# Gated feed-forward phases with rounded weights and sliding-window grouped-query attention

A Trainium2 kernel in raw Bass, and a series of changes to it. Each change is traced through the code, then its result is given.

The activations stay in SBUF in `keep.x`, and the feed-forward phase walks them in 8 tiles of 512 tokens with 6 steps of `m` each. In each step the tensor engine multiplies into PSUM banks, the scalar engine applies tanh and takes the high float32r part, the vector engine forms the gated product, and the GpSimd engine takes the low part. When `dram` is given, the phase also loads and rounds the weights, prepares scale and rope tables, and splits the attention weights over buffers that were needed only early. The attention phase goes over 16 batches and 4 key-value groups with a ring of 7 PSUM banks. Explicit semaphores, counted per step, order all engines and DMA queues.

## The inputs

The reference program's inputs, by name, type and shape:

~~~text
L0_attn_x: float32 [16, 256, 256]
L0_attn_Wq: float32 [2048, 256]
L0_attn_Wk: float32 [512, 256]
L0_attn_Wv: float32 [512, 256]
L0_attn_Wo: float32 [256, 2048]
L0_attn_qn_w: float32 [128]
L0_attn_kn_w: float32 [128]
L0_ffn_gate_w: float32 [256, 768]
L0_ffn_up_w: float32 [256, 768]
L0_ffn_down_w: float32 [768, 256]
L0_ffn_gate_scale: float32 [768]
L0_ffn_up_scale: float32 [768]
L0_ffn_down_scale: float32 [256]
~~~

## The kernel

This version passes the check below. Parts that the changes do not touch are left out, as marked.

~~~python
from contextlib import ExitStack
import numpy as np
import concourse.bass as bass
from concourse import mybir
ALU = mybir.AluOpType
ACT = mybir.ActivationFunctionType
F32 = mybir.dt.float32
F32R = mybir.dt.float32r
BF16 = mybir.dt.bfloat16
I32 = mybir.dt.int32
P = 128
BATCH, T, D = 16, 256, 256
HEADS, KV, DH = 16, 4, 128
GROUP = HEADS // KV
WINDOW = 64
I = 768
KC = D // P
M = I // P
SUB = BATCH * T // P
QKV = (HEADS + 2 * KV) * DH
LN_EPS = 1e-5
RMS_EPS = 1e-6
MASKED = -1e30
# ... lines 24 to 26 left out
class Phase:
    def __init__(self, nc, stack, semaphores, prefix):
        self.nc, self.stack, self.semaphores, self.prefix = nc, stack, semaphores, prefix
    def sb(self, name, shape, dt):
        return self.stack.enter_context(self.nc.sbuf_tensor(self.prefix + name, shape, dt))
    def ps(self, name, shape=(P, 512), dt=F32):
        return self.stack.enter_context(self.nc.psum_tensor(self.prefix + name, list(shape), dt))
    def sem(self, name):
        return self.semaphores.enter_context(self.nc.semaphore(self.prefix + name))
def stand(eng):
    eng.nop(nofuse=True)
def product(pe, out, parts, start=True, stop=True):
    for n, (w, x) in enumerate(parts):
        last = pe.matmul(out, w, x, start=start and n == 0, stop=stop and n == len(parts) - 1,
                         skip_group_check=True)
    return last
def three(w_hi, w_lo, x_hi, x_lo):
    return [(w_hi, x_hi), (w_hi, x_lo), (w_lo, x_hi)]
def ffn_phase(nc, semaphores, keep, prefix, dram=None, out_dram=None):
    TILE = 512
    SUBS = TILE // P
    TILES = BATCH * T // TILE
    GU_AHEAD = 3
    SPLIT = 4
    CH = 512
    RAW = 4
    LOW_AT = {1: [3, 3, 4, 4, 5, 5], TILES - 2: [1, 3, 3, 4, 4, 5, 5], TILES - 1: [1, 2, 2, 3, 3, 4, 4]}
    assert sum(len(steps) for steps in LOW_AT.values()) == (KC * QKV + HEADS * D) // CH
    with ExitStack() as stack:
        ph = Phase(nc, stack, semaphores, prefix)
        w8 = ph.sb("w8", [P, M, 3 * D], F32R)
        stats = ph.sb("stats", [P, SUBS, 6], F32)
        mv = ph.sb("mv", [P, SUBS, 2], F32)
        var = ph.sb("var", [P, SUBS], F32)
        rstd = ph.sb("rstd", [P, SUBS], F32)
        nmr = ph.sb("nmr", [P, SUBS], F32)
        power = ph.sb("power", [P, SUBS], F32)
        y = ph.sb("y", [P, SUBS, D], F32)
        yt_hi = ph.sb("yt_hi", [P, 2, KC, TILE], F32R)
        yt_lo = ph.sb("yt_lo", [P, 2, KC, TILE], F32R)
        th = ph.sb("th", [P, 2, TILE], F32)
        gated = ph.sb("gated", [P, 2, TILE], F32)
        h = ph.sb("h", [P, 2, TILE], F32)
        h_hi = ph.sb("h_hi", [P, SPLIT, TILE], F32R)
        h_lo = ph.sb("h_lo", [P, SPLIT, TILE], F32R)
        scaled = ph.sb("scaled", [P, 2, TILE], F32)
        if dram:
            raw = ph.sb("raw", [P, RAW, CH], F32)
            raw_loaded = [ph.sem(f"raw_loaded{k}") for k in range(RAW)]
            raw8, magic, q8, over, raw_scale, down_s, wrow, rope_raw = keep.early
            x_loaded = [ph.sem(f"x_loaded{t}") for t in range(TILES)]
            ffn_loaded = [ph.sem(f"ffn_loaded{m}") for m in range(M)]
            scales_loaded = ph.sem("scales_loaded")
            ident_loaded = ph.sem("ident_loaded")
            rope_loaded = ph.sem("rope_loaded")
            mask_loaded = ph.sem("mask_loaded")
            exponent = ph.sem("exponent")
            magic_ready = ph.sem("magic_ready")
            added = ph.sem("added")
            rounded = ph.sem("rounded")
            scaled_over = ph.sem("scaled_over")
            over_ready = ph.sem("over_ready")
            w8_kept = ph.sem("w8_kept")
            scales_ready = ph.sem("scales_ready")
            one_plus = ph.sem("one_plus")
            rope_ready = ph.sem("rope_ready")
            raw_hi = ph.sem("raw_hi")
            raw_split = ph.sem("raw_split")
        def chunks():
            wqkv = dram["wqkv_t"].rearrange("(k p) n -> p k n", p=P)
            wo = dram["wo_t"].rearrange("(h p) n -> p h n", p=P)
            found = []
            for k in range(KC):
                for c in range(QKV // CH):
                    at = slice(c * CH, (c + 1) * CH)
                    found.append((wqkv[:, k, at], keep.wqkv_hi[:, k, at], keep.wqkv_lo[:, k, at]))
            for c in range(HEADS * D // CH):
                at = slice(c * CH, (c + 1) * CH)
                heads = slice(c * CH // D, (c + 1) * CH // D)
                found.append((wo[:, heads, :], keep.wo_hi[:, at], keep.wo_lo[:, at]))
            return found
        gate = [ph.ps(f"gate{k}") for k in range(2)]
        up = [ph.ps(f"up{k}") for k in range(2)]
# ... lines 110 to 114 left out
        power_set = ph.sem("power_set")
        var_ready = ph.sem("var_ready")
        rstd_ready = ph.sem("rstd_ready")
        mr_ready = ph.sem("mr_ready")
        nmr_ready = ph.sem("nmr_ready")
        y_ready = ph.sem("y_ready")
        turned = ph.sem("turned")
        yt_hi_ready = ph.sem("yt_hi_ready")
        yt_ready = ph.sem("yt_ready")
        gate_ready = ph.sem("gate_ready")
        up_ready = ph.sem("up_ready")
        th_ready = ph.sem("th_ready")
        gate_used = ph.sem("gate_used")
        h_ready = ph.sem("h_ready")
        h_hi_ready = ph.sem("h_hi_ready")
        h_split = ph.sem("h_split")
        down_done = ph.sem("down_done")
        acc_used = ph.sem("acc_used")
        x_done = ph.sem("x_done")
        stored = ph.sem("stored")
        def wait(eng, sem, value):
            if not isinstance(value, int) or value > 0:
                eng.wait_ge(sem, value)
        def h_place(t, parity, m):
            return (parity * M + m) % SPLIT
        def chunks_of_step(t, m):
            if not dram or not isinstance(t, int):
                return []
            before = sum(len(steps) for tile, steps in LOW_AT.items() if tile < t)
            return [before + n for n, at in enumerate(LOW_AT.get(t, [])) if at == m]
        def pairs(eng, tile):
            tile(0, 0, 0, 2)
            tile(1, 1, 1, 2)
            with eng.Fori(1, TILES // 2 - 1) as pair:
                tile(2 * pair, 0, 2, 2)
                tile(2 * pair + 1, 1, 2, 2)
            tile(TILES - 2, 0, 2, 1)
            tile(TILES - 1, 1, 2, 0)
        def x_of(t):
            return keep.x[:, bass.ds(t * SUBS, SUBS), :]
        with nc.Block() as block:
            @block.tensor
            def _(pe):
                def turn_y(t):
                    pe.wait_ge(y_ready, SUBS * (t + 1))
                    wait(pe, yt_ready, KC * t)
                    for k in range(KC):
                        for s in range(SUBS):
                            last = pe.transpose(turn[k][:, s * P:(s + 1) * P], y[:, s, k * P:(k + 1) * P], keep.ident[:, :])
                        last.then_inc(turned, 1)
                def gate_up(t, parity, m):
                    step = t * M + m
                    if isinstance(t, int) and t == 0:
                        pe.wait_ge(w8_ready, m + 1 if dram else 2)
                    if m == 0:
                        pe.wait_ge(yt_ready, KC * (t + 1))
                    wait(pe, gate_used, step - 1)
                    for a, (bank, ready) in enumerate(((gate[m % 2], gate_ready), (up[m % 2], up_ready))):
                        if a:
                            wait(pe, h_ready, step - 1)
                        parts = []
                        for k in range(KC):
                            w = w8[:, m, a * D + k * P:a * D + (k + 1) * P]
                            parts += [(w, yt_hi[:, parity, k, :]), (w, yt_lo[:, parity, k, :])]
                        product(pe, bank[:, :], parts).then_inc(ready, 1)
                def down(t, parity, m):
                    step = t * M + m
                    pe.wait_ge(h_split, step + 1)
                    place = h_place(t, parity, m)
                    if m == 0:
                        wait(pe, acc_used, 2 * t)
                    w = w8[:, m, 2 * D:]
                    for s in range(SUBS):
                        at = slice(s * P, (s + 1) * P)
                        out = acc[s // 2][:, (s % 2) * D:(s % 2 + 1) * D]
                        last = product(pe, out, [(h_hi[:, place, at], w), (h_lo[:, place, at], w)],
                                       start=(m == 0 and s % 2 == 0), stop=(m == M - 1))
                    last.then_inc(down_done, 1)
                def tile(t, parity, before, after):
                    for m in range(M):
                        if m + GU_AHEAD < M:
                            gate_up(t, parity, m + GU_AHEAD)
                        elif after:
                            gate_up(t + 1, 1 - parity, m + GU_AHEAD - M)
                        down(t, parity, m)
                        if m == 0 and after:
                            turn_y(t + 1)
                if dram:
                    pe.wait_ge(ident_loaded, 16)
                turn_y(0)
                for m in range(GU_AHEAD):
                    gate_up(0, 0, m)
                pairs(pe, tile)
            @block.scalar
            def _(act):
                def normalise(t, subs):
                    act.wait_ge(nmr_ready, t + 1)
                    wait(act, turned, KC * t)
                    for s in subs:
                        act.activation(y[:, s, :], keep.x[:, bass.ds(t * SUBS + s, 1), :].rearrange("p a d -> p (a d)"), ACT.Identity,
                                       bias=nmr[:, s:s + 1], scale=rstd[:, s:s + 1]).then_inc(y_ready, 1)
                def yt_high(t, parity):
                    for k in range(KC):
                        act.wait_ge(turned, KC * t + k + 1)
                        if k == 0:
                            wait(act, up_ready, M * (t - 1))
                        act.activation(yt_hi[:, parity, k, :], turn[k][:, :], ACT.Copy).then_inc(yt_hi_ready, 1)
                def tanh(t, m):
                    step = t * M + m
                    act.wait_ge(gate_ready, step + 1)
                    wait(act, gate_used, step - 1)
                    act.activation(th[:, m % 2, :], gate[m % 2][:, :], ACT.Tanh, scale=keep.gate_half[:, m:m + 1]).then_inc(th_ready, 1)
                def tile(t, parity, before, after):
                    for m in range(M):
                        step = t * M + m
                        if m + 1 < M:
                            tanh(t, m + 1)
                        elif after:
                            tanh(t + 1, 0)
                        act.wait_ge(h_ready, step + 1)
                        wait(act, down_done, step - SPLIT + 1)
                        act.activation(h_hi[:, h_place(t, parity, m), :], h[:, m % 2, :], ACT.Copy).then_inc(h_hi_ready, 1)
                        first = dram and isinstance(t, int) and t == 0
                        if first and m >= M // 2:
                            for k in (2 * m - M, 2 * m - M + 1):
                                act.wait_ge(w8_ready, k + 1)
                                act.activation(keep.w8[:, k, :], w8[:, k, :].bitcast(F32), ACT.Copy).then_inc(w8_kept, 1)
                        for n in chunks_of_step(t, m + 1):
                            if n == 0:
                                act.wait_ge(w8_ready, M)
                                act.wait_ge(scales_ready, 3)
                                act.wait_ge(rope_ready, 8)
                            act.wait_ge(raw_loaded[n % RAW], 16 * (n // RAW + 1))
                            act.activation(chunks()[n][1], raw[:, n % RAW, :], ACT.Copy).then_inc(raw_hi, 1)
                        if m == 2 and after:
                            yt_high(t + 1, 1 - parity)
                        if first and m + GU_AHEAD < M:
                            overflow(m + GU_AHEAD)
                        if m in (4, 5) and after == 2:
                            normalise(t + 2, range(2 * (m - 4), 2 * (m - 3)))
                def overflow(m):
                    act.wait_ge(rounded, m + 1)
                    wait(act, w8_ready, m - 1)
                    act.activation(over[:, m % 2, :], q8[:, m % 2, :], ACT.Copy, scale=F8_OVER).then_inc(scaled_over, 1)
                    act.wait_ge(scaled_over, m + 1)
                    act.activation(over[:, m % 2, :], over[:, m % 2, :], ACT.Copy, scale=0.0).then_inc(over_ready, 1)
                if dram:
                    x_in = dram["x"].rearrange("b (t p) d -> p (b t) d", p=P)
                    def load_x(t):
                        act.dma_start(x_of(t), x_in[:, t * SUBS:(t + 1) * SUBS, :]).then_inc(x_loaded[t], 16)
                    load_x(0)
                    act.dma_start(keep.ident[:, :], dram["ident"]).then_inc(ident_loaded, 16)
                    act.dma_start(raw_scale[:, 0, :], dram["gate_s"]).then_inc(scales_loaded, 16)
                    act.dma_start(raw_scale[:, 1, :], dram["up_s"]).then_inc(scales_loaded, 16)
                    load_x(1)
                    act.dma_start(down_s[:, :], dram["down_s"].partition_broadcast(P)).then_inc(scales_loaded, 16)
                    act.dma_start(wrow[:, 0, :], dram["qn"].partition_broadcast(P)).then_inc(rope_loaded, 16)
                    act.dma_start(wrow[:, 1, :], dram["kn"].partition_broadcast(P)).then_inc(rope_loaded, 16)
                    act.dma_start(rope_raw[:, 0], dram["cos"].rearrange("(t p) d -> p t d", p=P)).then_inc(rope_loaded, 16)
                    act.dma_start(rope_raw[:, 1], dram["sin"].rearrange("(t p) d -> p t d", p=P)).then_inc(rope_loaded, 16)
                    act.dma_start(keep.mask[:, :], dram["mask"]).then_inc(mask_loaded, 16)
                    for t in range(2, TILES):
                        load_x(t)
                    normalise(0, range(SUBS))
                    overflow(0)
                    yt_high(0, 0)
                    overflow(1)
                    overflow(2)
                else:
                    act.activation(w8[:, 0:M // 2, :], keep.w8[:, 0:M // 2, :], ACT.Copy).then_inc(w8_ready, 1)
                    normalise(0, range(SUBS))
                    yt_high(0, 0)
                if dram:
                    act.wait_ge(scales_ready, 3)
                tanh(0, 0)
                normalise(1, range(SUBS))
                pairs(act, tile)
            @block.vector
            def _(dve):
                def statistics(t):
                    wait(dve, nmr_ready, t)
                    if dram and isinstance(t, int) and t < 4:
                        for part in range(t, t + 1 if t < 3 else TILES):
                            dve.wait_ge(x_loaded[part], 16)
                    for s in range(SUBS):
                        dve.bn_stats(stats[:, s, :], keep.x[:, bass.ds(t * SUBS + s, 1), :].rearrange("p a d -> p (a d)")).then_inc(stats_done, 1)
                    for s in range(SUBS):
                        dve.wait_ge(stats_done, SUBS * t + s + 1)
                        stand(dve)
                        dve.bn_aggr(mv[:, s, :], stats[:, s, :]).then_inc(mv_ready, 1)
                def yt_low(t, parity):
                    for k in range(KC):
                        dve.wait_ge(yt_hi_ready, KC * t + k + 1)
                        dve.tensor_tensor(yt_lo[:, parity, k, :], turn[k][:, :], yt_hi[:, parity, k, :].bitcast(F32), ALU.subtract).then_inc(yt_ready, 1)
                def scale_sums(t):
                    dve.wait_ge(down_done, M * (t + 1))
                    wait(dve, x_done, 2 * t)
                    for k in range(2):
                        scale = keep.down_half[:, None, :].broadcast_to([P, 2, D])
                        dve.tensor_tensor(scaled[:, k, :].rearrange("p (s d) -> p s d", d=D), acc[k][:, :].rearrange("p (s d) -> p s d", d=D),
                                          scale, ALU.mult).then_inc(acc_used, 1)
                def tile(t, parity, before, after):
                    for m in range(M):
                        step = t * M + m
                        dve.wait_ge(th_ready, step + 1)
                        dve.scalar_tensor_tensor(gated[:, m % 2, :], th[:, m % 2, :], 1.0, gate[m % 2][:, :], ALU.add, ALU.mult).then_inc(gate_used, 1)
                        dve.wait_ge(up_ready, step + 1)
                        dve.wait_ge(gate_used, step + 1)
                        wait(dve, h_split, step - 1)
                        dve.scalar_tensor_tensor(h[:, m % 2, :], up[m % 2][:, :], keep.gate_up[:, m:m + 1], gated[:, m % 2, :], ALU.mult, ALU.mult).then_inc(h_ready, 1)
                        if m == 1 and before:
                            scale_sums(t - 1)
                        if m == 2 and after:
                            yt_low(t + 1, 1 - parity)
                        if m == 0 and after == 2:
                            statistics(t + 2)
                        first = dram and isinstance(t, int) and t == 0
                        if first and m + GU_AHEAD < M:
                            round_weights(m + GU_AHEAD)
                        if dram and isinstance(t, int) and t == 1 and m == 0:
                            rope_tables()
                        for n in chunks_of_step(t, m):
                            hi, lo = chunks()[n][1:]
                            dve.wait_ge(raw_hi, n + 1)
                            dve.tensor_tensor(lo, raw[:, n % RAW, :], hi.bitcast(F32), ALU.subtract).then_inc(raw_split, 1)
                def round_weights(m):
                    w, mg, q = raw8[:, m, :], magic[:, m % 2, :], q8[:, m % 2, :]
                    dve.wait_ge(ffn_loaded[m], 16 * 3)
                    wait(dve, rounded, m - 1)
                    dve.tensor_scalar(mg.bitcast(I32), w.bitcast(I32), 0x7F800000, None, ALU.bitwise_and).then_inc(exponent, 1)
                    dve.wait_ge(exponent, m + 1)
                    dve.tensor_scalar(mg, mg, F8_MIN_NORMAL, F8_MAGIC, ALU.max, ALU.mult).then_inc(magic_ready, 1)
                    dve.wait_ge(magic_ready, m + 1)
                    dve.tensor_tensor(w, w, mg, ALU.add).then_inc(added, 1)
                    dve.wait_ge(added, m + 1)
                    wait(dve, w8_ready, m - 1)
                    dve.tensor_tensor(q, w, mg, ALU.subtract).then_inc(rounded, 1)
                def scale_tables():
                    dve.wait_ge(scales_loaded, 16 * 3)
                    dve.tensor_scalar(keep.gate_half[:, :], raw_scale[:, 0, :], 0.5, None, ALU.mult).then_inc(scales_ready, 1)
                    dve.scalar_tensor_tensor(keep.gate_up[:, :], raw_scale[:, 0, :], 0.5, raw_scale[:, 1, :], ALU.mult, ALU.mult).then_inc(scales_ready, 1)
                    dve.tensor_scalar(keep.down_half[:, :], down_s[:, :], 0.5, None, ALU.mult).then_inc(scales_ready, 1)
                def rope_tables():
                    dve.wait_ge(rope_loaded, 16 * 4)
                    dve.tensor_scalar(wrow[:, :, :], wrow[:, :, :], 1.0, None, ALU.add).then_inc(one_plus, 1)
                    dve.wait_ge(one_plus, 1)
                    for n in range(2):
                        w = wrow[:, n, :]
                        swapped = w.rearrange("p (s d) -> p s d", s=2)[:, ::-1, :]
                        for t in range(2):
                            dve.tensor_tensor(keep.rope[:, n, 0, t, :], rope_raw[:, 0, t, :], w, ALU.mult).then_inc(rope_ready, 1)
                            dve.tensor_tensor(keep.rope[:, n, 1, t, :].rearrange("p (s d) -> p s d", s=2),
                                              rope_raw[:, 1, t, :].rearrange("p (s d) -> p s d", s=2), swapped, ALU.mult).then_inc(rope_ready, 1)
                if dram:
                    statistics(0)
                    round_weights(0)
                    scale_tables()
                    round_weights(1)
                    yt_low(0, 0)
                    round_weights(2)
                    statistics(1)
                    dve.wait_ge(scales_ready, 3)
                else:
                    dve.tensor_copy(w8[:, M // 2:, :], keep.w8[:, M // 2:, :]).then_inc(w8_ready, 1)
                    statistics(0)
                    statistics(1)
                    yt_low(0, 0)
                pairs(dve, tile)
                scale_sums(TILES - 1)
            @block.gpsimd
            def _(pool):
                def rstd_of(t):
                    pool.wait_ge(mv_ready, SUBS * (t + 1))
                    wait(pool, y_ready, SUBS * t)
                    stand(pool)
                    pool.tensor_scalar(var[:, :], mv[:, :, 1], 1.0, LN_EPS, ALU.mult, ALU.add).then_inc(var_ready, 1)
                    pool.wait_ge(var_ready, t + 1)
                    pool.tensor_tensor(rstd[:, :], var[:, :], power[:, :], ALU.pow).then_inc(rstd_ready, 1)
                    pool.wait_ge(rstd_ready, t + 1)
                    pool.tensor_tensor(nmr[:, :], mv[:, :, 0], rstd[:, :], ALU.mult).then_inc(mr_ready, 1)
                    pool.wait_ge(mr_ready, t + 1)
                    stand(pool)
                    pool.tensor_scalar(nmr[:, :], nmr[:, :], -1.0, 1.0, ALU.mult, ALU.mult).then_inc(nmr_ready, 1)
                def finish_weights(m):
                    pool.wait_ge(over_ready, m + 1)
                    pool.tensor_tensor(w8[:, m, :], q8[:, m % 2, :], over[:, m % 2, :], ALU.add).then_inc(w8_ready, 1)
                def add_to_x(t, k):
                    pool.wait_ge(acc_used, 2 * t + k + 1)
                    at = keep.x[:, bass.ds(t * SUBS + 2 * k, 2), :].rearrange("p s d -> p (s d)")
                    pool.tensor_tensor(at, at, scaled[:, k, :], ALU.add).then_inc(x_done, 1)
                def tile(t, parity, before, after):
                    for m in range(M):
                        step = t * M + m
                        pool.wait_ge(h_hi_ready, step + 1)
                        place = h_place(t, parity, m)
                        pool.tensor_tensor(h_lo[:, place, :], h[:, m % 2, :], h_hi[:, place, :].bitcast(F32), ALU.subtract).then_inc(h_split, 1)
                        if dram and isinstance(t, int) and t == 0 and m + GU_AHEAD < M:
                            finish_weights(m + GU_AHEAD)
                        if m in (1, 2) and before:
                            add_to_x(t - 1, m - 1)
                        if m == 3 and after == 2:
                            rstd_of(t + 2)
                pool.memset(power[:, :], -0.5).then_inc(power_set, 1)
                pool.wait_ge(power_set, 1)
                rstd_of(0)
                if dram:
                    for m in range(GU_AHEAD):
                        finish_weights(m)
                rstd_of(1)
                pairs(pool, tile)
                add_to_x(TILES - 1, 0)
                add_to_x(TILES - 1, 1)
            @block.sync
            def _(sp):
                if dram:
                    gate_w = dram["gate_w"].rearrange("(k p) (m i) -> m p k i", p=P, i=P)
                    up_w = dram["up_w"].rearrange("(k p) (m i) -> m p k i", p=P, i=P)
                    down_w = dram["down_w"].rearrange("(m p) d -> m p d", p=P)
                    for m in range(M):
                        three_w = raw8[:, m, :].rearrange("p (a k i) -> p a k i", a=3, k=KC)
                        sp.dma_start(three_w[:, 0], gate_w[m]).then_inc(ffn_loaded[m], 16)
                        sp.dma_start(three_w[:, 1], up_w[m]).then_inc(ffn_loaded[m], 16)
                        sp.dma_start(raw8[:, m, 2 * D:], down_w[m]).then_inc(ffn_loaded[m], 16)
                    for n, (src, _hi, _lo) in enumerate(chunks()):
                        if n >= RAW:
                            sp.wait_ge(raw_split, n - RAW + 1)
                        place = raw[:, n % RAW, :]
                        if n >= KC * QKV // CH:
                            place = place.rearrange("p (h n) -> p h n", n=D)
                        sp.dma_start(place, src).then_inc(raw_loaded[n % RAW], 16)
                    sp.wait_ge(mask_loaded, 16)
                if out_dram is not None:
                    view = out_dram.rearrange("b (t p) d -> p (b t) d", p=P)
                    with sp.Fori(0, TILES) as t:
                        sp.wait_ge(x_done, 2 * t + 2)
                        sp.dma_start(view[:, bass.ds(t * SUBS, SUBS), :], x_of(t)).then_inc(stored, 16)
                    sp.wait_ge(stored, 16 * TILES)
RING = 7
def stages(b, g):
    if not isinstance(b, int):
        return True, True, True, True
    n, end = KV * b + g, KV * BATCH
    return n < end, n + 1 < end, 1 <= n <= end, n >= 2
def fills_of_batch(b):
    fills = []
    for g in range(KV if b < BATCH else 2):
        here, ahead, turns, sums = stages(b, g)
        two = [0, 1]
        order = [("J", [0], ahead), ("C", two, sums), ("P", [0, 1], turns), ("J", [1], ahead), ("P", [2, 3], turns),
# ... lines 464 to 466 left out
        fills += [(what, g, part) for what, parts, used in order if used for part in parts]
    return fills
BEFORE = [("Y", KV - 2, 0), ("K", KV - 2, 0), ("K", KV - 2, 1)] + [(what, KV - 1, t) for what in "JTQ" for t in range(2)]
FIRST, STEADY, LAST, AFTER = (fills_of_batch(b) for b in (0, 1, BATCH - 1, BATCH))
assert len(STEADY) % RING == 0 and FIRST[-RING:] == STEADY[-RING:]
class Fills:
    def __init__(self, b):
        self.b = b
        at = b if isinstance(b, int) else 1
        steady = len(BEFORE) + len(FIRST)
        self.own = {-1: BEFORE, 0: FIRST, BATCH - 1: LAST, BATCH: AFTER}.get(at, STEADY)
        self.former = {-1: [], 0: BEFORE, BATCH: LAST}.get(at, STEADY)
        self.start = {-1: 0, 0: len(BEFORE), BATCH: steady + len(LAST)}.get(at, steady)
    def bank(self, what, g, part):
        return (self.start + self.own.index((what, g, part))) % RING
    def contents_before(self, what, g, part):
        n = self.own.index((what, g, part)) - RING
        if n >= 0:
            return self.own[n], self.b
        return (self.former[n], self.b - 1) if self.former else None
def attention_phase(nc, semaphores, keep):
    QB = T // P
    SPAN = [P, P + WINDOW]
    SPANS = sum(SPAN)
    BLOCKS = 3
    HW = GROUP * P
    K_AT, V_AT = HEADS * DH, (HEADS + KV) * DH
    with ExitStack() as stack:
# ... lines 495 to 581 left out
        out_used = ph.sem("out_used")
        def wait(eng, sem, value):
            if not isinstance(value, int) or value > 0:
                eng.wait_ge(sem, value)
        def batches(eng, slot):
            def batch(b):
                for g in range(KV):
                    slot(b, g)
            batch(0)
            with eng.Fori(1, BATCH - 1) as b:
                batch(b)
            batch(BATCH - 1)
            slot(BATCH, 0)
            slot(BATCH, 1)
        def x_sub(b, t):
            return keep.x[:, bass.ds(b * QB + t, 1), :].rearrange("p a d -> p (a d)")
        def by_head(ap):
            return ap.rearrange("p (h d) -> p h d", h=GROUP)
        def halves(ap):
            return ap.rearrange("p (h s d) -> p h s d", h=GROUP, s=2)
        with nc.Block() as block:
            @block.tensor
            def _(pe):
# ... lines 605 to 615 left out
                def begin(f, what, g, part):
                    before = f.contents_before(what, g, part)
                    if before:
                        (what0, g0, part0), b0 = before
                        pe.wait_ge(*readers[what0](b0, g0, part0))
                    return ring[f.bank(what, g, part)]
                def turn_y(f):
                    b = f.b + 1
# ... lines 624 to 638 left out
                def turn_heads(bank, src, done):
                    for h in range(GROUP):
                        at = slice(h * P, (h + 1) * P)
                        last = pe.transpose(bank[:, at], src[:, at], keep.ident[:, :])
                    last.then_inc(done, 1)
                def turn_q(f, g, subs=range(QB)):
                    for t in subs:
                        bank = begin(f, "Q", g, t)
                        pe.wait_ge(q_added, QB * (KV * f.b + g + 1) + t + 1)
                        turn_heads(bank, q_cos[:, t, :], q_turned)
                def turn_k(f):
                    for t in range(QB):
                        bank = begin(f, "T", KV - 1, t)
                        pe.wait_ge(k_normed, QB * (f.b + 1) + t + 1)
                        turn_heads(bank, k_cos[:, t, :], k_turned)
# ... lines 654 to 744 left out
                def normalise(b):
                    act.wait_ge(nmr_ready, b + 1)
                    wait(act, y_turned, b)
                    for t in range(QB):
                        act.activation(y[:, t, :], x_sub(b, t), ACT.Identity, bias=nmr[:, t:t + 1], scale=rstd[:, t:t + 1]).then_inc(y_ready, 1)
                def squares_of(bank, t, ss, done):
                    for h in range(GROUP):
                        at = slice(h * P, (h + 1) * P)
                        act.activation(squares[:, t, at], bank[:, at], ACT.Square, accum_out=ss[:, t, h:h + 1]).then_inc(done, 1)
# ... lines 754 to 782 left out
                def high_y(f):
                    b = f.b + 1
                    act.wait_ge(y_turned, b + 1)
                    wait(act, q_projected, QB * KV * b)
                    act.activation(yt_hi[:, :, :], ring[f.bank("Y", KV - 2, 0)][:, :].rearrange("p (k t) -> p k t", k=KC), ACT.Copy).then_inc(yt_hi_ready, 1)
# ... lines 788 to 793 left out
                def high_v(f):
                    wait(act, ctx_summed, QB * KV * f.b)
                    for t in range(QB):
                        act.wait_ge(v_projected, QB * f.b + t + 1)
                        act.activation(v_hi[:, t, :], ring[f.bank("V", 1, t)][:, :], ACT.Copy).then_inc(v_hi_ready, 1)
# ... lines 799 to 856 left out
            def _(dve):
                def statistics(b):
                    wait(dve, nmr_ready, b)
                    for t in range(QB):
                        dve.bn_stats(stats[:, t, :], x_sub(b, t)).then_inc(stats_done, 1)
                    for t in range(QB):
                        dve.wait_ge(stats_done, QB * b + t + 1)
                        stand(dve)
                        dve.bn_aggr(mv[:, t, :], stats[:, t, :]).then_inc(mv_ready, 1)
                def rope(bank, table, t, by_cos, by_sin, cos_done, sin_done):
                    cos = keep.rope[:, table, 0, t, :]
                    sin = keep.rope[:, table, 1, t, :].rearrange("p (s d) -> p s d", s=2)
                    dve.tensor_tensor(by_head(by_cos[:, t, :]), by_head(bank[:, :]), cos[:, None, :].broadcast_to([P, GROUP, P]), ALU.mult).then_inc(cos_done, 1)
                    dve.tensor_tensor(halves(by_sin[:, t, :]), halves(bank[:, :])[:, :, ::-1, :],
                                      sin[:, None, :, :].broadcast_to([P, GROUP, 2, P // 2]), ALU.mult).then_inc(sin_done, 1)
                def rope_k(f):
                    b = f.b + 1
# ... lines 874 to 877 left out
                def rope_q(f, g, t):
                    n = KV * f.b + g + 1
                    dve.wait_ge(q_projected, QB * n + t + 1)
                    wait(dve, q_turned, QB * (n - 1) + t + 1)
                    rope(ring[f.bank("J", g, t)], 0, t, q_cos, q_sin, q_cos_done, q_sin_done)
                def maxima(f, g, h):
# ... lines 884 to 889 left out
                    for t in range(QB):
                        at = slice(first, first + SPAN[t])
                        dve.tensor_tensor_reduce(masked[:, h, at], bank[:, at], keep.mask[:, at], 1.0, -3e38, ALU.add, ALU.max,
                                                 top[:, h, t:t + 1]).then_inc(top_ready, 1)
                        first += SPAN[t]
# ... lines 895 to 898 left out
                def invert_totals(n, heads):
                    for h in heads:
                        dve.wait_ge(exp_done, QB * (GROUP * n + h + 1))
                        wait(dve, prob_ready, QB * (GROUP * (n - 1) + h + 1))
                        dve.reciprocal(inverse[:, h, :], total[:, h, :]).then_inc(inverse_ready, 1)
                def low(dst, hi, src, done):
                    dve.tensor_tensor(dst, src, hi.bitcast(F32), ALU.subtract).then_inc(done, 1)
                def low_y(f):
                    dve.wait_ge(yt_hi_ready, f.b + 2)
                    low(yt_lo[:, :, :], yt_hi[:, :, :], ring[f.bank("Y", KV - 2, 0)][:, :].rearrange("p (k t) -> p k t", k=KC), yt_ready)
                def low_k(f):
                    for t in range(QB):
                        at = slice(t * P, (t + 1) * P)
                        dve.wait_ge(kt_hi_ready, QB * (f.b + 1) + t + 1)
                        low(kt_lo[:, :, at], kt_hi[:, :, at], by_head(ring[f.bank("T", KV - 1, t)][:, :]), kt_ready)
                def low_v(f):
                    for t in range(QB):
                        dve.wait_ge(v_hi_ready, QB * f.b + t + 1)
                        low(v_lo[:, t, :], v_hi[:, t, :], ring[f.bank("V", 1, t)][:, :], v_ready)
                def low_q(f, g, subs=range(QB)):
                    n = KV * f.b + g + 1
                    for t in subs:
                        dve.wait_ge(qt_hi_ready, QB * n + t + 1)
                        low(qt_lo[:, t, :], qt_hi[:, t, :], ring[f.bank("Q", g, t)][:, :], qt_ready)
                def low_p(f, g, h):
                    at = slice(h * P, (h + 1) * P)
                    dve.wait_ge(pt_hi_ready, GROUP * (KV * f.b + g - 1) + h + 1)
                    low(pt_lo[:, :, at], pt_hi[:, :, at], ring[f.bank("P", g, h)][:, 0:BLOCKS * P].rearrange("p (k q) -> p k q", k=BLOCKS), pt_ready)
# ... lines 927 to 931 left out
                def add_output(b):
                    dve.wait_ge(projected, QB * KV * (b + 1))
                    at = keep.x[:, bass.ds(b * QB, QB), :].rearrange("p t d -> p (t d)")
                    dve.tensor_tensor(at, out[:, :], at, ALU.add).then_inc(out_used, 1)
                def slot(b, g):
# ... lines 937 to 946 left out
                    if sums:
                        low_c(f, g)
                    if g == 2 and sums and not (isinstance(b, int) and b == 0):
                        add_output(b - 1)
                    if turns:
# ... lines 952 to 997 left out
                def add_k(b, t):
                    pool.wait_ge(k_sin_done, QB * b + t + 1)
                    pool.tensor_tensor(k_cos[:, t, :], k_cos[:, t, :], k_sin[:, t, :], ALU.add).then_inc(k_added, 1)
# ... lines 1001 to 1006 left out
                def scale_k(b, t):
                    pool.wait_ge(k_rs_ready, b + 1)
                    pool.wait_ge(k_added, QB * b + t + 1)
                    pool.tensor_tensor(by_head(k_cos[:, t, :]), by_head(k_cos[:, t, :]), k_rs[:, t, :, None].broadcast_to([P, KV, DH]), ALU.mult).then_inc(k_normed, 1)
                def add_q(n, t):
                    pool.wait_ge(q_sin_done, QB * n + t + 1)
                    pool.tensor_tensor(q_cos[:, t, :], q_cos[:, t, :], q_sin[:, t, :], ALU.add).then_inc(q_added, 1)
# ... lines 1014 to 1065 left out
class Kept:
    def __init__(self, nc, stack):
        def sb(name, shape, dt):
            return stack.enter_context(nc.sbuf_tensor(name, shape, dt))
        self.x = sb("x", [P, SUB, D], F32)
        with ExitStack() as early:
            self.early = [early.enter_context(nc.sbuf_tensor(name, shape, F32)) for name, shape in (
                ("raw8", [P, M, 3 * D]), ("magic", [P, 2, 3 * D]), ("q8", [P, 2, 3 * D]), ("over", [P, 2, 3 * D]),
                ("raw_scale", [P, 2, M]), ("down_s", [P, D]), ("wrow", [P, 2, DH]), ("rope_raw", [P, 2, 2, DH]))]
        self.wqkv_hi = sb("wqkv_hi", [P, KC, QKV], F32R)
        self.wqkv_lo = sb("wqkv_lo", [P, KC, QKV], F32R)
# ... lines 1077 to 1083 left out
        self.ident = sb("ident", [P, P], F32)
        self.mask = sb("mask", [P, 2 * P + WINDOW], F32)
def build(nc, dram, out):
    with ExitStack() as stack:
# ... lines 1088 to 1091 left out
def constants():
    inv_freq = (1.0 / np.float32(10000.0) ** (np.arange(0, DH, 2, dtype=np.float32) / np.float32(DH))).astype(np.float32)
    freqs = np.arange(T, dtype=np.float32)[:, None] * inv_freq[None, :]
    cos, sin = np.cos(freqs), np.sin(freqs)
    q, k0, k1 = np.arange(P)[:, None], np.arange(P)[None, :], np.arange(-WINDOW, P)[None, :]
    seen = np.concatenate([(q >= k0) & (q - k0 <= WINDOW), (q >= k1) & (q - k1 <= WINDOW)], axis=1)
    return {
        "cos": np.concatenate([cos, cos], axis=1),
        "sin": np.concatenate([-sin, sin], axis=1),
        "mask": np.where(seen, np.float32(0), np.float32(MASKED)),
        "ident": np.eye(P, dtype=np.float32),
    }
def kernel(L0_attn_x, L0_attn_Wq, L0_attn_Wk, L0_attn_Wv, L0_attn_Wo, L0_attn_qn_w, L0_attn_kn_w,
# ... lines 1105 to 1107 left out
    given = {
        "x": L0_attn_x,
        "wqkv_t": np.concatenate([L0_attn_Wq, L0_attn_Wk, L0_attn_Wv], axis=0).T,
        "wo_t": np.asarray(L0_attn_Wo).T,
        "qn": L0_attn_qn_w, "kn": L0_attn_kn_w,
        "gate_w": L0_ffn_gate_w, "up_w": L0_ffn_up_w, "down_w": L0_ffn_down_w,
        "gate_s": np.asarray(L0_ffn_gate_scale).reshape(M, P).T, "up_s": np.asarray(L0_ffn_up_scale).reshape(M, P).T, "down_s": L0_ffn_down_scale,
    }
    given.update(constants())
    nc = bacc.Bacc("TRN2", target_bir_lowering=False, num_devices=1)
    arrays, dram = {}, {}
    for name, a in given.items():
        a = np.ascontiguousarray(a)
        arrays[f"in_{name}"] = a
        dram[name] = nc.dram_tensor(f"in_{name}", a.shape, mybir.dt.from_np(a.dtype), kind="ExternalInput").ap()
    out = nc.dram_tensor("out", (BATCH, T, D), F32, kind="ExternalOutput").ap()
    build(nc, dram, out)
    return run_bass_kernel_spmd(nc, [arrays], core_ids=[0]).results[0]["out"]
~~~

## The check

Each version is built for the chip and then run in the instruction-level simulator with its race detector on. The run must end, and the outputs must be finite and agree with the reference within bounds. A version can fail by a data race (a PSUM bank conflict among them), a semaphore race, a deadlock, NaN or inf, wrong values, a read of memory that it has not written, or a refusal by the build. The simulator fills memory that was never written with NaN and refuses most reads of bytes that still belong to an earlier tile.

## Change 1, to the kernel above

~~~diff
--- before.py
+++ after.py
@@ -152,6 +152,9 @@
             tile(TILES - 1, 1, 2, 0)
         def x_of(t):
             return keep.x[:, bass.ds(t * SUBS, SUBS), :]
+        def load_x(eng, t):
+            x_in = dram["x"].rearrange("b (t p) d -> p (b t) d", p=P)
+            eng.dma_start(x_of(t), x_in[:, t * SUBS:(t + 1) * SUBS, :]).then_inc(x_loaded[t], 16)
         with nc.Block() as block:
             @block.tensor
             def _(pe):
@@ -259,22 +262,11 @@
                     act.wait_ge(scaled_over, m + 1)
                     act.activation(over[:, m % 2, :], over[:, m % 2, :], ACT.Copy, scale=0.0).then_inc(over_ready, 1)
                 if dram:
-                    x_in = dram["x"].rearrange("b (t p) d -> p (b t) d", p=P)
-                    def load_x(t):
-                        act.dma_start(x_of(t), x_in[:, t * SUBS:(t + 1) * SUBS, :]).then_inc(x_loaded[t], 16)
-                    load_x(0)
+                    load_x(act, 0)
                     act.dma_start(keep.ident[:, :], dram["ident"]).then_inc(ident_loaded, 16)
                     act.dma_start(raw_scale[:, 0, :], dram["gate_s"]).then_inc(scales_loaded, 16)
                     act.dma_start(raw_scale[:, 1, :], dram["up_s"]).then_inc(scales_loaded, 16)
-                    load_x(1)
-                    act.dma_start(down_s[:, :], dram["down_s"].partition_broadcast(P)).then_inc(scales_loaded, 16)
-                    act.dma_start(wrow[:, 0, :], dram["qn"].partition_broadcast(P)).then_inc(rope_loaded, 16)
-                    act.dma_start(wrow[:, 1, :], dram["kn"].partition_broadcast(P)).then_inc(rope_loaded, 16)
-                    act.dma_start(rope_raw[:, 0], dram["cos"].rearrange("(t p) d -> p t d", p=P)).then_inc(rope_loaded, 16)
-                    act.dma_start(rope_raw[:, 1], dram["sin"].rearrange("(t p) d -> p t d", p=P)).then_inc(rope_loaded, 16)
-                    act.dma_start(keep.mask[:, :], dram["mask"]).then_inc(mask_loaded, 16)
-                    for t in range(2, TILES):
-                        load_x(t)
+                    load_x(act, 1)
                     normalise(0, range(SUBS))
                     overflow(0)
                     yt_high(0, 0)
@@ -285,7 +277,7 @@
                     normalise(0, range(SUBS))
                     yt_high(0, 0)
                 if dram:
-                    act.wait_ge(scales_ready, 3)
+                    act.wait_ge(scales_ready, 2)
                 tanh(0, 0)
                 normalise(1, range(SUBS))
                 pairs(act, tile)
@@ -308,6 +300,8 @@
                         dve.tensor_tensor(yt_lo[:, parity, k, :], turn[k][:, :], yt_hi[:, parity, k, :].bitcast(F32), ALU.subtract).then_inc(yt_ready, 1)
                 def scale_sums(t):
                     dve.wait_ge(down_done, M * (t + 1))
+                    if dram and isinstance(t, int) and t == 0:
+                        dve.wait_ge(scales_ready, 3)
                     wait(dve, x_done, 2 * t)
                     for k in range(2):
                         scale = keep.down_half[:, None, :].broadcast_to([P, 2, D])
@@ -350,11 +344,12 @@
                     wait(dve, w8_ready, m - 1)
                     dve.tensor_tensor(q, w, mg, ALU.subtract).then_inc(rounded, 1)
                 def scale_tables():
-                    dve.wait_ge(scales_loaded, 16 * 3)
+                    dve.wait_ge(scales_loaded, 16 * 2)
                     dve.tensor_scalar(keep.gate_half[:, :], raw_scale[:, 0, :], 0.5, None, ALU.mult).then_inc(scales_ready, 1)
                     dve.scalar_tensor_tensor(keep.gate_up[:, :], raw_scale[:, 0, :], 0.5, raw_scale[:, 1, :], ALU.mult, ALU.mult).then_inc(scales_ready, 1)
+                def rope_tables():
+                    dve.wait_ge(scales_loaded, 16 * 3)
                     dve.tensor_scalar(keep.down_half[:, :], down_s[:, :], 0.5, None, ALU.mult).then_inc(scales_ready, 1)
-                def rope_tables():
                     dve.wait_ge(rope_loaded, 16 * 4)
                     dve.tensor_scalar(wrow[:, :, :], wrow[:, :, :], 1.0, None, ALU.add).then_inc(one_plus, 1)
                     dve.wait_ge(one_plus, 1)
@@ -373,7 +368,7 @@
                     yt_low(0, 0)
                     round_weights(2)
                     statistics(1)
-                    dve.wait_ge(scales_ready, 3)
+                    dve.wait_ge(scales_ready, 2)
                 else:
                     dve.tensor_copy(w8[:, M // 2:, :], keep.w8[:, M // 2:, :]).then_inc(w8_ready, 1)
                     statistics(0)
@@ -435,6 +430,16 @@
                         sp.dma_start(three_w[:, 0], gate_w[m]).then_inc(ffn_loaded[m], 16)
                         sp.dma_start(three_w[:, 1], up_w[m]).then_inc(ffn_loaded[m], 16)
                         sp.dma_start(raw8[:, m, 2 * D:], down_w[m]).then_inc(ffn_loaded[m], 16)
+                        if m == GU_AHEAD:
+                            sp.dma_start(down_s[:, :], dram["down_s"].partition_broadcast(P)).then_inc(scales_loaded, 16)
+                            load_x(sp, 2)
+                    for t in range(3, TILES):
+                        load_x(sp, t)
+                    sp.dma_start(wrow[:, 0, :], dram["qn"].partition_broadcast(P)).then_inc(rope_loaded, 16)
+                    sp.dma_start(wrow[:, 1, :], dram["kn"].partition_broadcast(P)).then_inc(rope_loaded, 16)
+                    sp.dma_start(rope_raw[:, 0], dram["cos"].rearrange("(t p) d -> p t d", p=P)).then_inc(rope_loaded, 16)
+                    sp.dma_start(rope_raw[:, 1], dram["sin"].rearrange("(t p) d -> p t d", p=P)).then_inc(rope_loaded, 16)
+                    sp.dma_start(keep.mask[:, :], dram["mask"]).then_inc(mask_loaded, 16)
                     for n, (src, _hi, _lo) in enumerate(chunks()):
                         if n >= RAW:
                             sp.wait_ge(raw_split, n - RAW + 1)
~~~

The change moves the loads of `down_s`, the rope inputs, the mask and later tiles of `x` from the scalar to the sync queue, computes `down_half` in `rope_tables`, and lowers several scale waits. Two things are to be checked: whether `down_half` is complete before `scale_sums(0)` reads it, and whether `scales_loaded` at `16 * 2` in `scale_tables` can only mean that both halves of `raw_scale` have landed.

`keep.down_half` is written in `rope_tables`, which the vector engine calls in tile 1 at `m == 0`. `scale_sums(0)` follows in that tile at `m == 1`, with `dve.wait_ge(scales_ready, 3)` ahead of the read. `scales_ready` has three increments in all, for `gate_half`, `gate_up` and `down_half`, so 3 includes the third and this place holds.

`scales_loaded` gets 16 from each of three loads: both halves of `raw_scale` on the scalar queue and `down_s` on the sync queue. No wait stands ahead of the sync queue's load, so all three can be in flight while `scale_tables` waits for `16 * 2`.

The Trainium skill's page "DMA: Bandwidth & Descriptors" says that the engines behind the 16 increments finish independently, and that one DMA's increments can fill another's count. The `gate_s` and `down_s` loads alone give 16 + 16 = 32. The write of `gate_up` would then read `raw_scale[:, 1, :]` before `up_s` has landed. The wait has more than one way to be met, which is a semaphore race.

Verdict: it fails with a semaphore race.

Result: the version failed with a semaphore race.

~~~text
SemaphoreRace: DVE (I-1413) waits for semaphore $118 f_scales_loaded >= 32, which can be met by Activation (I-876) (incremented it to 16), Activation (I-877) (incremented it to 32) and also by Activation (I-877) (incremented it to 32), SP (I-2292) (incremented it to 48): on hardware the wait may pass after either.
~~~

## Change 2, to the kernel above

~~~diff
--- before.py
+++ after.py
@@ -373,7 +373,7 @@
                     yt_low(0, 0)
                     round_weights(2)
                     statistics(1)
-                    dve.wait_ge(scales_ready, 3)
+                    dve.wait_ge(scales_ready, 2)
                 else:
                     dve.tensor_copy(w8[:, M // 2:, :], keep.w8[:, M // 2:, :]).then_inc(w8_ready, 1)
                     statistics(0)
~~~

The change lowers the vector engine's wait on `scales_ready` ahead of `pairs(dve, tile)` from 3 to 2. Two things are to be checked: whether `keep.gate_up` is complete once `scales_ready` has reached 2, and whether some remaining wait orders the write of `keep.down_half` before `scale_sums(0)` reads it.

`scales_ready` is raised three times, all by the vector engine in `scale_tables`: by the writes of `gate_half`, `gate_up` and `down_half`, in that order. The Trainium skill's page "PSUM — Partial Sum Buffer" calls that engine's queue strict FIFO and says that an increment attached to an engine instruction fires on its completion. The second increment is therefore that of the `gate_up` write, and `dve.wait_ge(scales_ready, 2)` covers the read of `keep.gate_up` in the product for `h`.

`scale_sums(0)` runs in tile 1 at `m == 1`. The scalar engine has `act.wait_ge(scales_ready, 3)` ahead of `tanh(0, 0)`, whose activation gives `th_ready` its first increment. Inside `pairs` the vector engine begins with `dve.wait_ge(th_ready, step + 1)` at step 0, a wait for 1. That wait can pass only after the scalar engine has seen 3, so the write of `down_half` is complete before the first product of tile 0, a whole tile ahead of the read. Both reads stay ordered.

Verdict: it passes the check.

Result: the version passed the check.

## Change 3, to the kernel above

~~~diff
--- before.py
+++ after.py
@@ -285,7 +285,7 @@
                     normalise(0, range(SUBS))
                     yt_high(0, 0)
                 if dram:
-                    act.wait_ge(scales_ready, 3)
+                    act.wait_ge(scales_ready, 2)
                 tanh(0, 0)
                 normalise(1, range(SUBS))
                 pairs(act, tile)
~~~

The change lowers the scalar engine's wait on `scales_ready` ahead of `tanh(0, 0)` from 3 to 2. Two things are to be checked: whether `keep.gate_half` is complete once `scales_ready` has reached 2, and whether every later step that relied on the third increment, the reads of `keep.down_half` and the writes over the early buffers, is still ordered after it.

`keep.gate_half` is written by the first of three vector instructions in `scale_tables`, each of which raises `scales_ready` by 1; `gate_up` is the second and `down_half` the third. The vector engine's queue is strict FIFO, so a count of 2 means that the first two have completed. Of these tables `tanh` reads only `keep.gate_half`, as its scale, and `act.wait_ge(scales_ready, 2)` covers it.

`keep.down_half` is read by `scale_sums` on the vector engine, and `dve.wait_ge(scales_ready, 3)` stands ahead of `pairs(dve, tile)`, so ahead of `scale_sums(0)` in tile 1.

`down_s` lies among the early buffers, 41,008 bytes per partition, whose stack closes before `wqkv_hi` and `wqkv_lo`, together 49,152 bytes, are allocated. The scalar engine writes `wqkv_hi` only after the waits at `n == 0`, among them `act.wait_ge(scales_ready, 3)`. The vector engine writes `wqkv_lo` inside `pairs`, behind its own wait for 3. Every step that needs the third increment keeps a wait for it.

Verdict: it passes the check.

Result: the version passed the check.

## Change 4, to the kernel above

~~~diff
--- before.py
+++ after.py
@@ -350,11 +350,12 @@
                     wait(dve, w8_ready, m - 1)
                     dve.tensor_tensor(q, w, mg, ALU.subtract).then_inc(rounded, 1)
                 def scale_tables():
-                    dve.wait_ge(scales_loaded, 16 * 3)
+                    dve.wait_ge(scales_loaded, 16 * 2)
                     dve.tensor_scalar(keep.gate_half[:, :], raw_scale[:, 0, :], 0.5, None, ALU.mult).then_inc(scales_ready, 1)
                     dve.scalar_tensor_tensor(keep.gate_up[:, :], raw_scale[:, 0, :], 0.5, raw_scale[:, 1, :], ALU.mult, ALU.mult).then_inc(scales_ready, 1)
+                def rope_tables():
+                    dve.wait_ge(scales_loaded, 16 * 3)
                     dve.tensor_scalar(keep.down_half[:, :], down_s[:, :], 0.5, None, ALU.mult).then_inc(scales_ready, 1)
-                def rope_tables():
                     dve.wait_ge(rope_loaded, 16 * 4)
                     dve.tensor_scalar(wrow[:, :, :], wrow[:, :, :], 1.0, None, ALU.add).then_inc(one_plus, 1)
                     dve.wait_ge(one_plus, 1)
~~~

The change makes `scale_tables` wait for `16 * 2` on `scales_loaded` and moves the computation of `keep.down_half`, with the third increment of `scales_ready`, into `rope_tables`. Two things are to be checked: whether `scales_loaded` at `16 * 2` can only mean that both halves of `raw_scale` have landed, and whether the third increment of `scales_ready` can be issued before any engine's wait for 3 needs it.

`scales_loaded` gets 16 from each of three loads, all issued by the scalar engine: `gate_s`, `up_s` and, after `load_x(1)`, `down_s`. No wait stands between them, so all three can be in flight while `scale_tables` waits for `16 * 2`. Each spans 128 partitions and runs on 16 DMA engines, each adding 1 when its own share lands; the Trainium skill's page "DMA: Bandwidth & Descriptors" says that they finish independently. Fifteen engines done with the first two loads give 30, and two of these done with `down_s` give 32, while the sixteenth engine's shares of `raw_scale` are missing. The count has two meanings, and the wait is a semaphore race.

The third increment of `scales_ready` now comes from `rope_tables`, in tile 1, inside `pairs(dve, tile)`. The vector engine's own `dve.wait_ge(scales_ready, 3)` stands ahead of `pairs`, so at 2 it waits for an increment that only it can issue, later. That second fault is a deadlock, but `scale_tables` stands earlier in the vector stream, so the race is met first.

Verdict: it fails with a semaphore race.

Result: the version failed with a semaphore race.

~~~text
SemaphoreRace: DVE (I-1425) waits for semaphore $118 f_scales_loaded >= 32, which can be met by Activation (I-876) (incremented it to 16), Activation (I-877) (incremented it to 32) and also by Activation (I-877) (incremented it to 32), Activation (I-879) (incremented it to 48): on hardware the wait may pass after either.
~~~
